# A change to a kernel

A Trainium2 kernel in Tile for eight cores. Each change is traced through the code before it is run; then its result is given, and at the end why.

## The inputs

From the reference program:

~~~python
kernel_name = 'mk_seq_postln_d1_jaxref_r8_49287e'
~~~

The reference program's inputs, by name, type and shape, before any split over the cores:

~~~text
L0_attn_hidden_states: bfloat16 [4, 512, 256]
L0_attn_w_qkv: bfloat16 [768, 256]
L0_attn_w_o: bfloat16 [256, 256]
L0_ffn_router_w: bfloat16 [256, 16]
L0_ffn_W1: bfloat16 [16, 256, 512]
L0_ffn_W2: bfloat16 [16, 512, 256]
~~~

## The kernel

This version passes the check below.

~~~python
import concourse.bass as bass
from concourse import mybir
AF = mybir.ActivationFunctionType
OP = mybir.AluOpType
BF = mybir.dt.bfloat16
F32 = mybir.dt.float32
AX = mybir.AxisListType
NH, NE, CAP, EPS = 16, 16, 64, 1e-5
def input_shard_spec():
    return {"L0_attn_hidden_states": (("core_a", "core_b"), None, None)}
def kernel(tc, ins, outs):
    nc = tc.nc
    x = ins["L0_attn_hidden_states"]
    wqkv, wo, rw = ins["L0_attn_w_qkv"], ins["L0_attn_w_o"], ins["L0_ffn_router_w"]
    W1, W2 = ins["L0_ffn_W1"], ins["L0_ffn_W2"]
    out = outs[0]
    PS = bass.MemoryType.PSUM
    from contextlib import ExitStack
    es = ExitStack()
    cst = es.enter_context(tc.tile_pool(name="cst", bufs=1))
    big = es.enter_context(tc.tile_pool(name="big", bufs=1))
    wk = es.enter_context(tc.tile_pool(name="wk", bufs=2))
    wq_sb = big.tile([128, 6, 256], BF, name="wq_sb")
    wq_v = wqkv.rearrange("(b p) h -> p b h", p=128)
    x_sb = big.tile([128, 4, 256], BF, name="x_sb")
    msk = cst.tile([128, 2], F32, name="msk")
    w1_sb = big.tile([128, NE, 2, 512], BF, name="w1_sb")
    w2_sb = big.tile([128, NE, 4, 256], BF, name="w2_sb")
    wo_sb = big.tile([128, 2, 256], BF, name="wo_sb")
    raug = cst.tile([128, 2, 17], BF, name="raug")
    nc.sync.dma_start(out=x_sb[:], in_=x[0].rearrange("(b p) h -> p b h", p=128))
    nc.scalar.dma_start(out=wq_sb[:, 0:4], in_=wq_v[:, 0:4])
    nc.sync.dma_start(out=wq_sb[:, 4:6], in_=wq_v[:, 4:6])
    nc.sync.dma_start(out=wo_sb[:], in_=wo.rearrange("(b p) h -> p b h", p=128))
    nc.sync.dma_start(out=raug[:, :, 0:16], in_=rw.rearrange("(b p) e -> p b e", p=128))
    for e0, e1 in ((0, 4), (4, 8), (8, 12), (12, 16)):
        nc.sync.dma_start(out=w1_sb[:, e0:e1], in_=W1[e0:e1].rearrange("e (b p) f -> p e b f", p=128))
    for e0, e1 in ((0, 4), (4, 8), (8, 12), (12, 14), (14, 16)):
        nc.sync.dma_start(out=w2_sb[:, e0:e1], in_=W2[e0:e1].rearrange("e (b p) f -> p e b f", p=128))
    hv = nc.vector.partition_id() % 2
    ha = nc.scalar.partition_id() % 2
    hp_ = nc.tensor.partition_id() % 2
    nc.scalar.preload_act_table(AF.Exp)
    warm = cst.tile([128, 512], BF, name="warm")
    nc.vector.memset(warm[:], 0.0)
    par = cst.tile([128, 2], F32, name="par")
    nc.vector.memset(par[:, 0:1], 0.0)
    nc.vector.memset(par[:, 1:2], 1.0)
    nc.vector.tensor_copy(msk[:, 0:1], par[:, bass.ds(hv, 1)])
    nc.vector.tensor_copy(msk[:, 1:2], par[:, bass.ds(1 - hv, 1)])
    ident = cst.tile([128, 128], BF, name="ident")
    nc.gpsimd.memset(ident[:], 1.0)
    nc.gpsimd.affine_select(out=ident[:], in_=ident[:], compare_op=OP.is_equal, fill=0.0, base=0,
                            pattern=[[-1, 128]], channel_multiplier=1)
    hmask = cst.tile([128, 8], F32, name="hmask")
    nc.gpsimd.memset(hmask[:], 0.25)
    nc.gpsimd.affine_select(out=hmask[:], in_=hmask[:], compare_op=OP.is_ge, fill=0.0, base=0,
                            pattern=[[-16, 8]], channel_multiplier=1)
    nc.gpsimd.affine_select(out=hmask[:], in_=hmask[:], compare_op=OP.is_ge, fill=0.0, base=15,
                            pattern=[[16, 8]], channel_multiplier=-1)
    causal = cst.tile([128, 128], BF, name="causal")
    nc.gpsimd.memset(causal[:], 1.0)
    nc.gpsimd.affine_select(out=causal[:], in_=causal[:], compare_op=OP.is_ge, fill=0.0, base=0,
                            pattern=[[1, 128]], channel_multiplier=-1)
    cbias = cst.tile([128, 4, 128], BF, name="cbias")
    nc.gpsimd.memset(cbias[:], 0.0)
    nc.gpsimd.affine_select(out=cbias[:], in_=cbias[:], compare_op=OP.is_ge, fill=-1e30, base=0,
                            pattern=[[0, 4], [1, 128]], channel_multiplier=-1)
    v_sb = big.tile([128, 4, NH, 17], BF, name="v_sb")
    nc.gpsimd.memset(v_sb[:, :, :, 16:17], 1.0)
    below = cst.tile([128, 128], BF, name="below")
    nc.gpsimd.memset(below[:], 1.0)
    nc.gpsimd.affine_select(out=below[:], in_=below[:], compare_op=OP.is_gt, fill=0.0, base=0,
                            pattern=[[1, 128]], channel_multiplier=-1)
    ones = cst.tile([128, 128], BF, name="ones")
    nc.gpsimd.memset(ones[:], 1.0)
    mhalf = cst.tile([128, 1], F32, name="mhalf")
    nc.gpsimd.memset(mhalf[:], -0.5)
    eps = cst.tile([128, 1], F32, name="eps")
    nc.gpsimd.memset(eps[:], EPS)
    nc.gpsimd.memset(raug[:, :, 16:17], 1.0 / 256)
    slotno = cst.tile([128, CAP, NE], BF, name="slotno")
    nc.gpsimd.iota(slotno[:], pattern=[[1, CAP], [0, NE]], base=-256, channel_multiplier=0,
                   allow_small_or_imprecise_dtypes=True)
    wT = big.tile([128, 2, 768], BF, name="wT")
    xT = big.tile([128, 4, 2, 128], BF, name="xT")
    woM = big.tile([128, 2, 273], BF, name="woM")
    qm = big.tile([128, 2, 8, 256], BF, name="qm")
    qs = big.tile([128, 2, 256], BF, name="qs")
    kT = big.tile([128, 2, 512], BF, name="kT")
    v5 = big.tile([128, 2, NH * 17], BF, name="v5")
    csum = cst.tile([128, 16], F32, name="csum")
    at = big.tile([128, 2, 256], BF, name="at")
    atT = big.tile([128, 2, 2, 128], BF, name="atT")
    x1h = big.tile([128, 2, 256], BF, name="x1h")
    sel = big.tile([128, 2, CAP, NE], BF, name="sel")
    selw = big.tile([128, 2, CAP, NE], BF, name="selw")
    selT = big.tile([128, 2, 8, 128], BF, name="selT")
    xsT = big.tile([128, 2, NE, CAP], BF, name="xsT")
    hT = big.tile([128, NE, 4, CAP], BF, name="hT")
    y_sb = big.tile([128, 8, 256], BF, name="y_sb")
    fin = [big.tile([128, 256], BF, name=f"fin{a}") for a in range(2)]
    every = [big.tile([128, 8, 256], BF, name=f"every{a}") for a in range(2)]
    top = cst.tile([128, 2, NE], BF, name="top")
    ET = mybir.EngineType
    order = tc.manual_schedule(engines={ET.PE, ET.Activation, ET.DVE, ET.Pool, ET.SP})
    es_m = ExitStack()
    es_m.enter_context(order)
    stack = ExitStack()
    psm = es.enter_context(tc.tile_pool(name="psm", bufs=2, space=PS, reuse_waits="tile"))
    ps = stack.enter_context(tc.tile_pool(name="ps0", bufs=6, space=PS, reuse_waits="tile"))
    def bank(dt=F32, tag="b", bufs=None):
        return (psm if tag == "m" else ps).tile([128, 512 if dt == F32 else 1024], dt, name=tag, tag=tag, bufs=bufs)
    def double():
        return ps.tile([128, 1024], F32, name="sc", tag="sc", bufs=2)
    vcopy = nc.vector.tensor_copy
    acopy = nc.scalar.copy
    def busy(n, t, cols=512):
        for _ in range(n):
            nc.tensor.matmul(t[:, 0:cols], lhsT=warm[:, 0:128], rhs=warm[:, 0:cols])
    def chunks(ap):
        return ap.rearrange("p d (b c) -> p d b c", c=128)
    def transposes(tv, src, blks):
        tv = tv.rearrange("p (d b c) -> p d b c", d=2, b=len(blks))
        for i, b in enumerate(blks):
            for d in range(2):
                nc.tensor.transpose(tv[:, d, i, :], src[:, b, d * 128:(d + 1) * 128], ident[:])
        return tv
    busy(6, bank())
    tx = bank(BF)
    for b in range(4):
        for d in range(2):
            c0 = (b * 2 + d) * 128
            nc.tensor.transpose(tx[:, c0:c0 + 128], x_sb[:, b, d * 128:(d + 1) * 128], ident[:])
    tw0 = transposes(bank(BF)[:, 0:512], wq_sb, [0, 2])
    tw1 = transposes(bank(BF)[:, 0:512], wq_sb, [1, 3])
    def slot(eng, s, off):
        eng(xT[:, s].rearrange("p d c -> p (d c)"), tx[:, bass.ds(off, 256)])
    slot(vcopy, 0, hv * 256)
    slot(vcopy, 1, 768 - hv * 256)
    vcopy(chunks(wT[:])[:, :, 0:3:2], tw0)
    slot(acopy, 2, 256 - ha * 256)
    slot(acopy, 3, 512 - ha * 512)
    acopy(chunks(wT[:])[:, :, 1:4:2], tw1)
    def q_project(t):
        q = bank()
        for d in range(2):
            nc.tensor.matmul(q[:, 0:256], lhsT=wT[:, d, t * 128:(t + 1) * 128], rhs=xT[:, 0:2, d, :],
                             start=(d == 0), stop=(d == 1))
        return q
    def k_project(t, s0, n):
        k = bank()
        for d in range(2):
            nc.tensor.matmul(k[:, 0:n * 128], lhsT=wT[:, d, 256 + t * 128:256 + (t + 1) * 128],
                             rhs=xT[:, s0:s0 + n, d, :], start=(d == 0), stop=(d == 1))
        return k
    def heads(t, js, eng):
        for j in js:
            eng.tensor_scalar(out=qm[:, t, j, :], in0=qs[:, t, :], scalar1=hmask[:, j:j + 1], scalar2=None,
                              op0=OP.mult)
    KB = {"AA": 0, "BA": 0, "BB": 128, "BC": 256, "55": 384}
    VB = {"AA": 0, "BA": 0, "BB": 1, "BC": 2}
    units = [("AA", 0), ("55", 0), ("AA", 1), ("55", 1), ("BB", 0), ("BA", 0), ("BC", 0), ("BB", 1), ("BA", 1),
             ("BC", 1)]
    started = [False, False]
    scs, pts = {}, {}
    def scores(u):
        kind, t = units[u]
        if u == 0:
            h0, h1 = bank(), bank()
            scs[u] = [h0[:], h1[:]]
            halves = scs[u]
        else:
            sc = double()
            scs[u] = [sc[:]]
            halves = [sc[:, 0:512], sc[:, 512:1024]]
        q0 = 128 - hp_ * 128 if kind == "55" else 0 if kind == "AA" else 128
        for g in range(2):
            nc.tensor.matmul(halves[g], lhsT=kT[:, t, KB[kind]:KB[kind] + 128],
                             rhs=qm[:, t, 4 * g:4 * g + 4, bass.ds(q0, 128)], start=True, stop=(kind != "AA"))
            if kind == "AA":
                nc.tensor.matmul(halves[g], lhsT=ident[:], rhs=cbias[:].rearrange("p j c -> p (j c)"),
                                 start=False, stop=True)
    def expo(u):
        pt = pts[u] = wk.tile([128, 8, 128], BF, name="pt", bufs=5)
        pf = pt[:].rearrange("p j c -> p (j c)")
        n = 1024 // len(scs[u])
        for i, piece in enumerate(scs[u]):
            nc.scalar.activation(pf[:, i * n:(i + 1) * n], piece, AF.Exp)
    def mask(u, eng):
        pt = pts[u]
        eng.tensor_tensor(out=pt[:], in0=pt[:], in1=causal[:, None, :].to_broadcast([128, 8, 128]), op=OP.mult)
    def pv(u, tiles=(0, 1)):
        kind, t = units[u]
        for a in tiles:
            if kind != "55" and a != (kind[0] == "B"):
                continue
            for j in range(8):
                hh = t * 8 + j
                v = v5[:, a, hh * 17:hh * 17 + 17] if kind == "55" else v_sb[:, VB[kind], hh, :]
                nc.tensor.matmul(o_ps[a][:, hh, :], lhsT=pts[u][:, j, :], rhs=v, start=not started[a],
                                 stop=(u == 3 + 6 * a), skip_group_check=True)
                started[a] = True
    q0 = q_project(0)
    vcopy(qs[:, 0, :], q0[:, 0:256])
    ka = k_project(0, 0, 2)
    acopy(kT[:, 0, 0:256], ka[:, 0:256])
    kb = k_project(0, 2, 2)
    q1 = q_project(1)
    heads(0, range(6), nc.vector)
    heads(0, (6, 7), nc.gpsimd)
    tv = transposes(bank(BF)[:, 0:512], wq_sb, [4, 5])
    scores(0)
    acopy(kT[:, 0, 256:512], kb[:, 0:256])
    k1 = k_project(1, 0, 4)
    acopy(chunks(wT[:])[:, :, 4:6], tv)
    expo(0)
    vcopy(qs[:, 1, :], q1[:, 0:256])
    acopy(kT[:, 1, :], k1[:])
    heads(1, range(5), nc.vector)
    heads(1, (5, 6, 7), nc.gpsimd)
    vps = []
    for g in range(2):
        v_ps = bank(tag="m")
        vps.append(v_ps)
        for i in range(2):
            for d in range(2):
                nc.tensor.matmul(v_ps[:, i * 256:(i + 1) * 256], lhsT=xT[:, 2 * g + i, d, :],
                                 rhs=wT[:, d, 512:768], start=(d == 0), stop=(d == 1))
    for g in range(2):
        vcopy(v_sb[:, 2 * g:2 * g + 2, :, 0:16], vps[g][:].rearrange("p (b h c) -> p b h c", b=2, h=NH))
    stack.close()
    ps = stack.enter_context(tc.tile_pool(name="ps1", bufs=2, space=PS, reuse_waits="tile"))
    scores(1)
    expo(1)
    for i in range(2):
        nc.vector.tensor_scalar(out=v5[:, i, :], in0=v_sb[:, 3].rearrange("p h c -> p (h c)"),
                                scalar1=msk[:, i:i + 1], scalar2=None, op0=OP.mult)
    scores(2)
    expo(2)
    o_ps = [ps.tile([128, NH, 17], F32, name="o", tag="o") for i in range(2)]
    pv(0)
    scores(3)
    expo(3)
    pv(1)
    tv = transposes(bank(BF, "m")[:, 0:512], wo_sb, [0, 1])
    vcopy(chunks(woM[:, :, 0:256]), tv)
    m_ps = bank(tag="m")
    for t in range(2):
        for o in range(2):
            nc.tensor.matmul(m_ps[:, t * 17:(t + 1) * 17], lhsT=wo_sb[:, o, t * 128:(t + 1) * 128],
                             rhs=raug[:, o, :], start=(o == 0), stop=(o == 1))
    for o in range(2):
        nc.tensor.matmul(m_ps[:, 64:80], lhsT=ones[:], rhs=raug[:, o, 0:16], start=(o == 0), stop=(o == 1))
    vcopy(woM[:, :, 256:273], m_ps[:, 0:34].rearrange("p (t c) -> p t c", t=2))
    vcopy(csum[:], m_ps[:, 64:80])
    def stats(src):
        st = wk.tile([128, 6], F32, name="st")
        nc.vector.bn_stats(st[:], src)
        mv = wk.tile([128, 2], F32, name="mv")
        nc.vector.bn_aggr(mv[:], st[:])
        rstd = wk.tile([128, 1], F32, name="rstd", bufs=4)
        ve = wk.tile([128, 1], F32, name="ve")
        nc.vector.tensor_scalar_add(ve[:], mv[:, 1:2], EPS)
        nc.gpsimd.tensor_tensor(out=rstd[:], in0=ve[:], in1=mhalf[:], op=OP.pow)
        return mv, rstd
    def shift(mv, rstd):
        nb = wk.tile([128, 1], F32, name="nb", bufs=4)
        nc.vector.scalar_tensor_tensor(out=nb[:], in0=mv[:, 0:1], scalar=-1.0, in1=rstd[:], op0=OP.mult, op1=OP.mult)
        return nb
    def attn_out(a, t):
        rec = wk.tile([128, 8, 1], F32, name="rec")
        nc.vector.reciprocal(rec[:], o_ps[a][:, t * 8:t * 8 + 8, 16:17])
        nc.vector.tensor_tensor(out=at[:, a, t * 128:(t + 1) * 128].rearrange("p (h c) -> p h c", h=8),
                                in0=o_ps[a][:, t * 8:t * 8 + 8, 0:16], in1=rec[:].to_broadcast([128, 8, 16]),
                                op=OP.mult)
    def attn_turn(a, t):
        tp = bank(BF, "m")
        nc.tensor.transpose(tp[:, 0:128], at[:, a, t * 128:(t + 1) * 128], ident[:])
        vcopy(atT[:, a, t, :], tp[:, 0:128])
    def base(a):
        mm = bank(tag='m')
        blk = 3 - hp_ if a else hp_
        nc.tensor.matmul(mm[:, 0:256], lhsT=ident[:], rhs=x_sb[:, bass.ds(blk, 1), :], start=True, stop=False,
                         skip_group_check=True)
        for d in range(2):
            nc.tensor.matmul(mm[:, 256:273], lhsT=xT[:, a, d, :], rhs=raug[:, d, :], start=False, stop=False,
                             skip_group_check=True)
        return mm
    def oproj(a, t, mm):
        nc.tensor.matmul(mm[:, 0:273], lhsT=atT[:, a, t, :], rhs=woM[:, t, :], start=False, stop=(t == 1),
                         skip_group_check=True)
    def route(a, mm):
        lg = wk.tile([128, NE], F32, name="lg")
        v8 = wk.tile([128, 8], F32, name="v8")
        mv, rstd = stats(mm[:, 0:256])
        nc.vector.scalar_tensor_tensor(out=lg[:], in0=csum[:], scalar=mm[:, 272:273], in1=mm[:, 256:272],
                                       op0=OP.mult, op1=OP.subtract, reverse1=True)
        nc.vector.max(v8[:], lg[:])
        nc.vector.tensor_scalar(out=top[:, a, :], in0=lg[:], scalar1=v8[:, 1:2], scalar2=None, op0=OP.is_ge)
        g = wk.tile([128, 2], F32, name="g")
        nc.vector.tensor_tensor(out=g[:, 0:1], in0=v8[:, 0:1], in1=v8[:, 1:2], op=OP.subtract)
        return dict(lg=lg, v8=v8, rstd=rstd, mv=mv, g=g)
    def rank(a, st):
        rp = bank(tag="m")
        if a:
            nc.tensor.matmul(rp[:, 0:16], lhsT=ones[:], rhs=top[:, 0, :], start=True, stop=False)
        nc.tensor.matmul(rp[:, 0:16], lhsT=below[:], rhs=top[:, a, :], start=(a == 0), stop=True)
        rr = st["rr"] = wk.tile([128, NE], BF, name="rr")
        nc.vector.scalar_tensor_tensor(out=rr[:], in0=top[:, a, :], scalar=-256.0, in1=rp[:, 0:16],
                                       op0=OP.mult, op1=OP.add)
    def select(a, st, g):
        e = slice(g * 8, g * 8 + 8)
        nc.vector.tensor_tensor(out=sel[:, a, :, e], in0=slotno[:, :, e],
                                in1=st["rr"][:, None, e].to_broadcast([128, CAP, 8]), op=OP.is_equal)
    def normed(a, mm, st, eng):
        if eng is nc.scalar:
            nb = shift(st["mv"], st["rstd"])
            nc.scalar.activation(x1h[:, a, :], mm[:, 0:256], AF.Identity, bias=nb[:], scale=st["rstd"][:])
        else:
            nc.vector.tensor_scalar(out=x1h[:, a, :], in0=mm[:, 0:256], scalar1=st["mv"][:, 0:1],
                                    scalar2=st["rstd"][:], op0=OP.subtract, op1=OP.mult)
    def weigh(a, st):
        g, v8, lg = st["g"], st["v8"], st["lg"]
        nc.vector.tensor_tensor(out=g[:, 0:1], in0=g[:, 0:1], in1=st["rstd"][:], op=OP.mult)
        nc.scalar.activation(g[:, 0:1], g[:, 0:1], AF.Tanh, scale=0.5)
        nc.vector.tensor_scalar(out=g[:, 1:2], in0=g[:, 0:1], scalar1=-0.5, scalar2=0.5, op0=OP.mult, op1=OP.add)
        wt = wk.tile([128, NE], F32, name="wt")
        nc.vector.tensor_scalar(out=wt[:], in0=lg[:], scalar1=v8[:, 0:1], scalar2=g[:, 0:1],
                                op0=OP.is_ge, op1=OP.mult)
        wb = wk.tile([128, NE], BF, name="wb")
        nc.vector.scalar_tensor_tensor(out=wb[:], in0=top[:, a, :], scalar=g[:, 1:2], in1=wt[:],
                                       op0=OP.mult, op1=OP.add)
        nc.vector.tensor_tensor(out=selw[:, a], in0=sel[:, a], in1=wb[:, None, :].to_broadcast([128, CAP, NE]),
                                op=OP.mult)
    def turn(a, tp, eng):
        for pr in range(8):
            for i in range(2):
                nc.tensor.transpose(tp[i * 64:(i + 1) * 64, pr * 128:(pr + 1) * 128], selw[:, a, :, 2 * pr + i],
                                    ident[:])
        eng(selT[:, a].rearrange("p q t -> p (q t)"), tp[:])
    scores(4)
    attn_out(0, 0)
    pv(2)
    pv(3)
    expo(4)
    attn_out(0, 1)
    mask(4, nc.vector)
    scores(5)
    attn_turn(0, 0)
    attn_turn(0, 1)
    expo(5)
    mmA = base(0)
    oproj(0, 0, mmA)
    oproj(0, 1, mmA)
    pv(4)
    scores(6)
    expo(6)
    stA = route(0, mmA)
    pv(5)
    scores(7)
    expo(7)
    rank(0, stA)
    select(0, stA, 0)
    select(0, stA, 1)
    mask(7, nc.vector)
    normed(0, mmA, stA, nc.vector)
    pv(6)
    scores(8)
    expo(8)
    attn_out(1, 0)
    mmB = base(1)
    pv(7)
    scores(9)
    weigh(0, stA)
    expo(9)
    nc.scalar.preload_act_table(AF.Silu)
    attn_turn(1, 0)
    oproj(1, 0, mmB)
    pv(8)
    pv(9)
    attn_out(1, 1)
    attn_turn(1, 1)
    oproj(1, 1, mmB)
    stB = route(1, mmB)
    stack.close()
    ps = stack.enter_context(tc.tile_pool(name="ps2", bufs=6, space=PS, reuse_waits="tile"))
    gp = [bank() for g in range(4)]
    def gather(g, a):
        for d in range(2):
            nc.tensor.matmul(gp[2 * g + d][:], lhsT=x1h[:, a, d * 128:(d + 1) * 128],
                             rhs=sel[:, a, :, 8 * g:8 * g + 8].rearrange("p c e -> p e c"),
                             start=(a == 0), stop=(a == 1))
    gather(0, 0)
    rank(1, stB)
    gather(1, 0)
    select(1, stB, 0)
    normed(1, mmB, stB, nc.scalar)
    select(1, stB, 1)
    turn(0, bank(BF), acopy)
    for g in range(2):
        gather(g, 1)
        for d in range(2):
            (acopy if d == 0 else vcopy)(xsT[:, d, 8 * g:8 * g + 8, :].rearrange("p e c -> p (e c)"),
                                         gp[2 * g + d][:])
    weigh(1, stB)
    def up(pr):
        hp = bank()
        for i in range(2):
            e = pr * 2 + i
            for f in range(4):
                c0 = (i * 4 + f) * CAP
                for d in range(2):
                    nc.tensor.matmul(hp[:, c0:c0 + CAP], lhsT=w1_sb[:, e, d, f * 128:(f + 1) * 128],
                                     rhs=xsT[:, d, e, :], start=(d == 0), stop=(d == 1))
        nc.scalar.activation(hT[:, 2 * pr:2 * pr + 2].rearrange("p e f c -> p (e f c)"), hp[:], AF.Silu)
    def down(pr):
        yp = bank()
        for f in range(4):
            for i in range(2):
                nc.tensor.matmul(yp[i * 64:(i + 1) * 64, 0:256],
                                 lhsT=hT[:, pr * 2 + i, f, :], rhs=w2_sb[:, pr * 2 + i, f, :],
                                 start=(f == 0), stop=(f == 3), skip_group_check=True)
        (vcopy if pr % 2 else acopy)(y_sb[:, pr, :], yp[:, 0:256])
    for pr in range(8):
        up(pr)
    turn(1, bank(BF), vcopy)
    nc.scalar.preload_act_table(AF.Sqrt)
    for pr in range(8):
        down(pr)
    mvs = []
    for a in range(2):
        cp = bank()
        nc.tensor.matmul(cp[:, 0:256], lhsT=ident[:], rhs=x1h[:, a, :], start=True, stop=False)
        for pr in range(8):
            nc.tensor.matmul(cp[:, 0:256], lhsT=selT[:, a, pr, :], rhs=y_sb[:, pr, :], start=False, stop=(pr == 7))
        st = wk.tile([128, 6], F32, name="st")
        nc.vector.bn_stats(st[:], cp[:, 0:256])
        mv = wk.tile([128, 2], F32, name="mv")
        nc.vector.bn_aggr(mv[:], st[:])
        sd = wk.tile([128, 2], F32, name="sd")
        nc.scalar.activation(sd[:, 0:1], mv[:, 1:2], AF.Sqrt, bias=eps[:])
        nc.vector.reciprocal(sd[:, 1:2], sd[:, 0:1])
        nc.vector.tensor_scalar(out=fin[a][:], in0=cp[:, 0:256], scalar1=mv[:, 0:1], scalar2=sd[:, 1:2],
                                op0=OP.subtract, op1=OP.mult)
    es_m.close()
    with tc.collective(replica_groups=[list(range(8))], shared_outs=[e[:] for e in every], sems=2) as cc:
        for a in range(2):
            n = cc.remote_dma_broadcast_einops(every[a][:], fin[a][:], remote_sem=cc.sems[a], repeat="R p f -> S p R f")
        for a in range(2):
            cc.wait_inc(cc.sems[a], n, acquire=[every[a][:]])
    for a in range(2):
        ev = every[a][:].rearrange("p (b h) f -> p b h f", h=2)
        for hh in range(2):
            blk = hh if a == 0 else 3 - hh
            eng = nc.sync if hh == 0 else nc.scalar
            eng.dma_start(out=out[:, blk * 128:(blk + 1) * 128, :].rearrange("b p f -> p b f"), in_=ev[:, :, hh, :])
    stack.close()
    es.close()
~~~

## The check

Each version is built for the chip and then run in the instruction-level simulator with its race detector on. The run must end, and the outputs must be finite and agree with the reference within bounds. A version can fail by a data race, a semaphore race, a deadlock, NaN or inf, wrong values, a read of memory that it has not written, or a refusal by the build. The simulator fills memory that was never written with NaN and refuses most reads of bytes that still belong to an earlier tile. Tile gives a tile its slot at its first write; tiles of one tag take their slots in the order in which the code first writes them, while other ready work may be reordered; a deadlock over slots is found when the kernel is built. The race detector takes semaphore waits and drains, with what follows from them, as order. Queue order serves between TensorE's matmuls and transposes, except in the row-tile case below; on another engine it does not order a compute instruction's write after an earlier compute instruction's read, whatever the distance. It also counts as data races, when nothing orders them, two engines on one PSUM bank and 32-partition quadrant, reads included; two matmuls from different row tiles of one tiling mode into one bank and quadrant; and two Pool instructions in which different Q7 cores both read or both write the same 16 partitions, the cores being counted from each operand's start partition. A wait on an engine's compute instruction covers its earlier compute instructions. Most reads of SBUF or PSUM bytes last written under another tensor's name are refused, padding included.

## Change 1, to the kernel above

~~~diff
--- before.py
+++ after.py
@@ -149,7 +149,7 @@
                              start=(d == 0), stop=(d == 1))
         return q
     def k_project(t, s0, n):
-        k = bank()
+        k = bank(tag="m" if t else "b")
         for d in range(2):
             nc.tensor.matmul(k[:, 0:n * 128], lhsT=wT[:, d, 256 + t * 128:256 + (t + 1) * 128],
                              rhs=xT[:, s0:s0 + n, d, :], start=(d == 0), stop=(d == 1))
@@ -162,7 +162,7 @@
     VB = {"AA": 0, "BA": 0, "BB": 1, "BC": 2}
     units = [("AA", 0), ("55", 0), ("AA", 1), ("55", 1), ("BB", 0), ("BA", 0), ("BC", 0), ("BB", 1), ("BA", 1),
              ("BC", 1)]
-    started = [False, False]
+    started = set()
     scs, pts = {}, {}
     def scores(u):
         kind, t = units[u]
@@ -182,7 +182,7 @@
                 nc.tensor.matmul(halves[g], lhsT=ident[:], rhs=cbias[:].rearrange("p j c -> p (j c)"),
                                  start=False, stop=True)
     def expo(u):
-        pt = pts[u] = wk.tile([128, 8, 128], BF, name="pt", bufs=5)
+        pt = pts[u] = wk.tile([128, 8, 128], BF, name="pt", bufs=6)
         pf = pt[:].rearrange("p j c -> p (j c)")
         n = 1024 // len(scs[u])
         for i, piece in enumerate(scs[u]):
@@ -195,30 +195,35 @@
         for a in tiles:
             if kind != "55" and a != (kind[0] == "B"):
                 continue
+            o = outs_ps[a, t]
             for j in range(8):
                 hh = t * 8 + j
                 v = v5[:, a, hh * 17:hh * 17 + 17] if kind == "55" else v_sb[:, VB[kind], hh, :]
-                nc.tensor.matmul(o_ps[a][:, hh, :], lhsT=pts[u][:, j, :], rhs=v, start=not started[a],
-                                 stop=(u == 3 + 6 * a), skip_group_check=True)
-                started[a] = True
+                nc.tensor.matmul(o[:, hh, :], lhsT=pts[u][:, j, :], rhs=v, start=id(o) not in started,
+                                 stop=(j == 7), skip_group_check=True)
+                started.add(id(o))
     q0 = q_project(0)
     vcopy(qs[:, 0, :], q0[:, 0:256])
+    for j in (6, 7):
+        nc.scalar.mul(qm[:, 0, j, :], q0[:, 0:256], hmask[:, j:j + 1])
     ka = k_project(0, 0, 2)
     acopy(kT[:, 0, 0:256], ka[:, 0:256])
     kb = k_project(0, 2, 2)
     q1 = q_project(1)
     heads(0, range(6), nc.vector)
-    heads(0, (6, 7), nc.gpsimd)
     tv = transposes(bank(BF)[:, 0:512], wq_sb, [4, 5])
+    k1 = k_project(1, 0, 4)
     scores(0)
     acopy(kT[:, 0, 256:512], kb[:, 0:256])
-    k1 = k_project(1, 0, 4)
-    acopy(chunks(wT[:])[:, :, 4:6], tv)
     expo(0)
     vcopy(qs[:, 1, :], q1[:, 0:256])
+    acopy(chunks(wT[:])[:, :, 4:6], tv)
+    stack.close()
+    ps = stack.enter_context(tc.tile_pool(name="ps1", bufs=2, space=PS, reuse_waits="tile"))
+    scores(1)
+    expo(1)
+    heads(1, range(8), nc.vector)
     acopy(kT[:, 1, :], k1[:])
-    heads(1, range(5), nc.vector)
-    heads(1, (5, 6, 7), nc.gpsimd)
     vps = []
     for g in range(2):
         v_ps = bank(tag="m")
@@ -227,21 +232,19 @@
             for d in range(2):
                 nc.tensor.matmul(v_ps[:, i * 256:(i + 1) * 256], lhsT=xT[:, 2 * g + i, d, :],
                                  rhs=wT[:, d, 512:768], start=(d == 0), stop=(d == 1))
+    scores(2)
+    expo(2)
     for g in range(2):
         vcopy(v_sb[:, 2 * g:2 * g + 2, :, 0:16], vps[g][:].rearrange("p (b h c) -> p b h c", b=2, h=NH))
-    stack.close()
-    ps = stack.enter_context(tc.tile_pool(name="ps1", bufs=2, space=PS, reuse_waits="tile"))
-    scores(1)
-    expo(1)
     for i in range(2):
         nc.vector.tensor_scalar(out=v5[:, i, :], in0=v_sb[:, 3].rearrange("p h c -> p (h c)"),
                                 scalar1=msk[:, i:i + 1], scalar2=None, op0=OP.mult)
-    scores(2)
-    expo(2)
-    o_ps = [ps.tile([128, NH, 17], F32, name="o", tag="o") for i in range(2)]
-    pv(0)
+    oA = ps.tile([128, NH, 17], F32, name="o", tag="o")
+    oB0 = ps.tile([128, NH, 17], F32, name="o", tag="o")
+    outs_ps = {(0, 0): oA, (0, 1): oA, (1, 0): oB0}
     scores(3)
     expo(3)
+    pv(0)
     pv(1)
     tv = transposes(bank(BF, "m")[:, 0:512], wo_sb, [0, 1])
     vcopy(chunks(woM[:, :, 0:256]), tv)
@@ -268,16 +271,18 @@
         nb = wk.tile([128, 1], F32, name="nb", bufs=4)
         nc.vector.scalar_tensor_tensor(out=nb[:], in0=mv[:, 0:1], scalar=-1.0, in1=rstd[:], op0=OP.mult, op1=OP.mult)
         return nb
-    def attn_out(a, t):
-        rec = wk.tile([128, 8, 1], F32, name="rec")
-        nc.vector.reciprocal(rec[:], o_ps[a][:, t * 8:t * 8 + 8, 16:17])
-        nc.vector.tensor_tensor(out=at[:, a, t * 128:(t + 1) * 128].rearrange("p (h c) -> p h c", h=8),
-                                in0=o_ps[a][:, t * 8:t * 8 + 8, 0:16], in1=rec[:].to_broadcast([128, 8, 16]),
+    def attn_out(a, t0, n):
+        o = outs_ps[a, t0]
+        rec = wk.tile([128, 8 * n, 1], F32, name="rec")
+        nc.vector.reciprocal(rec[:], o[:, t0 * 8:t0 * 8 + 8 * n, 16:17])
+        nc.vector.tensor_tensor(out=at[:, a, t0 * 128:(t0 + n) * 128].rearrange("p (h c) -> p h c", c=16),
+                                in0=o[:, t0 * 8:t0 * 8 + 8 * n, 0:16], in1=rec[:].to_broadcast([128, 8 * n, 16]),
                                 op=OP.mult)
-    def attn_turn(a, t):
+    def attn_turn(a, t0, n):
         tp = bank(BF, "m")
-        nc.tensor.transpose(tp[:, 0:128], at[:, a, t * 128:(t + 1) * 128], ident[:])
-        vcopy(atT[:, a, t, :], tp[:, 0:128])
+        for t in range(t0, t0 + n):
+            nc.tensor.transpose(tp[:, t * 128:(t + 1) * 128], at[:, a, t * 128:(t + 1) * 128], ident[:])
+        vcopy(atT[:, a, t0:t0 + n, :].rearrange("p t c -> p (t c)"), tp[:, t0 * 128:(t0 + n) * 128])
     def base(a):
         mm = bank(tag='m')
         blk = 3 - hp_ if a else hp_
@@ -340,47 +345,49 @@
                                     ident[:])
         eng(selT[:, a].rearrange("p q t -> p (q t)"), tp[:])
     scores(4)
-    attn_out(0, 0)
+    expo(4)
     pv(2)
-    pv(3)
-    expo(4)
-    attn_out(0, 1)
+    pv(3, (0,))
+    attn_out(0, 0, 2)
+    scores(5)
+    expo(5)
+    attn_turn(0, 0, 2)
     mask(4, nc.vector)
-    scores(5)
-    attn_turn(0, 0)
-    attn_turn(0, 1)
-    expo(5)
+    scores(6)
+    expo(6)
     mmA = base(0)
     oproj(0, 0, mmA)
     oproj(0, 1, mmA)
     pv(4)
-    scores(6)
-    expo(6)
+    pv(5)
     stA = route(0, mmA)
-    pv(5)
     scores(7)
     expo(7)
     rank(0, stA)
+    pv(6)
+    outs_ps[1, 1] = ps.tile([128, NH, 17], F32, name="o", tag="o")
     select(0, stA, 0)
     select(0, stA, 1)
     mask(7, nc.vector)
-    normed(0, mmA, stA, nc.vector)
-    pv(6)
     scores(8)
     expo(8)
-    attn_out(1, 0)
-    mmB = base(1)
+    attn_out(1, 0, 1)
+    normed(0, mmA, stA, nc.vector)
+    pv(3, (1,))
     pv(7)
     scores(9)
+    mmB = base(1)
+    attn_turn(1, 0, 1)
     weigh(0, stA)
     expo(9)
     nc.scalar.preload_act_table(AF.Silu)
-    attn_turn(1, 0)
     oproj(1, 0, mmB)
     pv(8)
+    tpA = bank(BF, "m")
     pv(9)
-    attn_out(1, 1)
-    attn_turn(1, 1)
+    attn_out(1, 1, 1)
+    turn(0, tpA, acopy)
+    attn_turn(1, 1, 1)
     oproj(1, 1, mmB)
     stB = route(1, mmB)
     stack.close()
@@ -392,12 +399,11 @@
                              rhs=sel[:, a, :, 8 * g:8 * g + 8].rearrange("p c e -> p e c"),
                              start=(a == 0), stop=(a == 1))
     gather(0, 0)
+    normed(1, mmB, stB, nc.scalar)
     rank(1, stB)
     gather(1, 0)
     select(1, stB, 0)
-    normed(1, mmB, stB, nc.scalar)
     select(1, stB, 1)
-    turn(0, bank(BF), acopy)
     for g in range(2):
         gather(g, 1)
         for d in range(2):
@@ -428,9 +434,10 @@
     nc.scalar.preload_act_table(AF.Sqrt)
     for pr in range(8):
         down(pr)
-    mvs = []
+    cps = []
     for a in range(2):
         cp = bank()
+        cps.append(cp)
         nc.tensor.matmul(cp[:, 0:256], lhsT=ident[:], rhs=x1h[:, a, :], start=True, stop=False)
         for pr in range(8):
             nc.tensor.matmul(cp[:, 0:256], lhsT=selT[:, a, pr, :], rhs=y_sb[:, pr, :], start=False, stop=(pr == 7))
@@ -441,8 +448,12 @@
         sd = wk.tile([128, 2], F32, name="sd")
         nc.scalar.activation(sd[:, 0:1], mv[:, 1:2], AF.Sqrt, bias=eps[:])
         nc.vector.reciprocal(sd[:, 1:2], sd[:, 0:1])
-        nc.vector.tensor_scalar(out=fin[a][:], in0=cp[:, 0:256], scalar1=mv[:, 0:1], scalar2=sd[:, 1:2],
-                                op0=OP.subtract, op1=OP.mult)
+        if a == 0:
+            nb = shift(mv, sd[:, 1:2])
+            nc.scalar.activation(fin[a][:], cp[:, 0:256], AF.Identity, bias=nb[:], scale=sd[:, 1:2])
+        else:
+            nc.vector.tensor_scalar(out=fin[a][:], in0=cp[:, 0:256], scalar1=mv[:, 0:1], scalar2=sd[:, 1:2],
+                                    op0=OP.subtract, op1=OP.mult)
     es_m.close()
     with tc.collective(replica_groups=[list(range(8))], shared_outs=[e[:] for e in every], sems=2) as cc:
         for a in range(2):
~~~

### Trace

1. The diff in order.
 - `k_project`: `k1` takes psm tag "m" (2 slots) instead of ps0 "b".
 - `started` becomes a set of `id(o)`; `pt` goes from 5 to 6 slots.
 - `pv`: picks `outs_ps[a, t]`, with `stop=(j == 7)`.
 - Head: two `nc.scalar.mul` read `q0` into `qm[:, 0, 6:8]`; the Pool heads go; `k1` moves before `scores(0)`; the `wT[4:6]` copy moves after `expo(0)`; ps0 closes earlier; `scores(1)`, `scores(2)` move around the V projection.
 - `o_ps` becomes `oA`, `oB0` and a third tile, tag "o", 2 slots.
 - `attn_out`, `attn_turn` take `t0, n`.
 - The middle is reordered; `turn(0)` uses an "m" tile `tpA`.
 - `normed(1)` moves before `rank(1)`; `mvs` gives way to `cps`; `fin[0]` is written by ScalarE.

2. `nc.scalar.mul(qm[:, 0, j, :], q0[:, 0:256], hmask[:, j:j + 1])`. Is it legal and equal in value? The Trainium skill says ACTIVATE takes a per-partition [128,1] scale and ScalarE reads PSUM. The output is bf16 SBUF, 256 columns. `hmask` holds 0.25 or 0, so scaling before or after the bf16 rounding gives the same number. `hmask` is filled on Pool under that name much earlier. `vcopy(qs[:, 0, :], q0...)` reads the same bank from VectorE, but Tile serializes two engines on one bank of one tensor. Heads 0-5 on VectorE and 6-7 on ScalarE fill all eight.

3. ps0 slots, tag "b", six: busy, tx, tw0, tw1, q0, ka; then kb, q1, tv, h0, h1 reuse the first five. h1 needs q0's readers: the `qs` copy and the two muls, all issued before `scores(0)`. ps1 then needs 2x2 banks for "sc" and 2 for "o", six in all, plus 2 of psm: eight. The last ps0 readers are `expo(0)`, `vcopy(qs[:, 1, :])` and the `wT[4:6]` copy; all precede `scores(1)` in code, and none waits for it.

4. Does `k1` in "m" block the V projection? ScalarE runs expo(0), wT copy, expo(1), kT[1] copy. PE runs scores(1), vps0, vps1, scores(2). vps0 takes the second slot; vps1 waits for the kT[1] copy, which waits for expo(1), which waits for scores(1), earlier on PE. No cycle. `scores(1)` is ("55", 0): it needs `kT[:, 0, 384:512]`, copied before `expo(0)`, and `qm[:, 0]`. `scores(2)` is ("AA", 1) and comes after `heads(1, range(8), nc.vector)` and the kT[1] copy.

5. The rest of "m": tv, m_ps, tp(0), mmA, rpA, mmB, tp(1,0), tpA, tp(1,1), rpB.
 - tv and m_ps need vps0 and vps1 released by the `v_sb` copies, which VectorE runs before.
 - rpA: mmA is live, tp(0) was freed by its `vcopy`.
 - mmB: rpA is freed by `rr`, and mmA by `normed(0)`, whichever comes first.
 - tp(1,0): mmB is live, the other slot becomes free.
 - tpA: takes tp(1,0)'s slot after its copy; its first write is in `turn(0, tpA, acopy)`, after `pv(9)` and before tp(1,1), matching code order.
 - tp(1,1): mmB is live until `normed(1)`, so it needs tpA freed by the ScalarE `acopy`. That follows expo(9) and the Silu preload; expo(9) needs scores(9), long before on PE.
 - rpB: takes tp(1,1)'s slot.
 Would strict rotation give tpA the slot of mmB? Slots come from a free pool, so the freed one is taken. Closed.

6. `pt`, six slots: expo(6) needs pv(0), expo(7) pv(1), expo(8) pv(2), expo(9) pv(4), since pt3 is held until `pv(3, (1,))`. `pv(4)` precedes `scores(9)` on PE, so expo(9) is not circular. Growth is 2048 bytes per partition against a total near 160 KiB.

7. "o" tiles of 16*17*4 = 1088 bytes, one bank each.
 - pv(0), ("AA", 0): a=1 is skipped before the lookup; oA first matmul has start, which clears the bank's bits.
 - pv(1): adds to oA heads 0-7; first on oB0 has start.
 - pv(2): oA heads 8-15 without start; bits are clear, so the first write overwrites. `pv(3, (0,))` adds.
 - The third tile is entered in `outs_ps[1, 1]` before `pv(3, (1,))`, whose hh=8 matmul has start. Its slot is oA's, after `attn_out(0, 0, 2)` on VectorE, issued earlier and dependent only on pv(3, (0,)).
 - oB0 receives units 1, 4, 5, 6; `attn_out(1, 0, 1)` follows pv(6). Third: 3, 7, 8, 9; `attn_out(1, 1, 1)` follows pv(9) and reads only heads 8-15, so the unwritten columns 0-135 are untouched.
 The ids stay distinct because the dictionary holds every tile. The Trainium skill says `last_mm` has no observable effect on hardware, and these matmuls carry `skip_group_check=True`, so `stop` at j=7 alone changes nothing.

8. `attn_out(0, 0, 2)`: `at` is 256 wide, split as 16 heads of 16; `rec` is [128, 16, 1]. `attn_turn(0, 0, 2)` transposes to columns 0-127 and 128-255 and copies 256. `attn_turn(1, 1, 1)` writes and reads columns 128-255 only. Shapes agree.

9. Middle order for a cycle. VectorE: attn_out(0), tp copy, mask(4), route(0), rr, selects, mask(7), attn_out(1,0), normed(0), tp(1,0) copy, weigh(0). PE: pv(4) after mask(4); rank(0) after route; pv(6); scores(8); pv(3b); pv(7) after mask(7); scores(9); mmB; transpose. ScalarE: expo(8), Tanh of `weigh`, expo(9). Tanh waits for VectorE past the tp(1,0) copy, which waits for PE past scores(9), which needs expo(7) only; pv(7) needs mask(7) only. expo(9) then frees pv(9). It runs forward.

10. `turn(0)` reads `selw[:, 0]`, written in `weigh(0)` on VectorE before; all 128 partitions and 1024 bf16 columns of tpA are filled by 16 transposes before the copy. `normed(1)` reads mmB before rpB; `gather(1, 1)` and the residual come later than x1h[:, 1].

11. `shift(mv, sd[:, 1:2])`: `rstd[:]` re-slices an AP, which is ordinary indexing. nb = -mean*rstd, and Identity gives cp*rstd + nb, the same normalization. `nb` has 4 slots and this is its second use. Identity is filler present in every activation set, so after Sqrt it needs no other table. cp is read by VectorE then ScalarE through nb and sd dependencies.

12. No fault was met. The riskiest new access is tpA and tp(1,1) sharing the one "m" slot beside live mmB; `turn(0, tpA, acopy)` placed before `attn_turn(1, 1, 1)`, with expo(9) already satisfiable, closes it. The forecast is a pass, with residual risk in slot ordering.

Verdict before the run: it passes the check (chance of passing: 86 in 100).

### Result

The version passed the check.

## Why change 1 passed

A near version deadlocked:

~~~text
concourse.bass_interp.DeadlockException: Deadlock detected!
Core 0, ins I-271, BassTilePoolBoundary (release boundary of pool ps0) from kernel.py::221 deadlocked waiting for instruction I-288, InstTensorCopy from kernel.py::226 to complete in instruction I-271
Core 0, ins I-271, BassTilePoolBoundary (release boundary of pool ps0) from kernel.py::221 deadlocked waiting for instruction I-942, BassTileRelease from test.py::544 to start in instruction I-271
Core 0, ins I-272, BassTilePoolBoundary (alloc boundary of pool ps1) from kernel.py::222 deadlocked waiting for instruction I-271, BassTilePoolBoundary (release boundary of pool ps0) from kernel.py::221 to start in instruction I-272
[cut]
~~~

From that version to this one:

~~~diff
--- before.py
+++ after.py
@@ -150,5 +150,5 @@
         return q
     def k_project(t, s0, n):
-        k = bank()
+        k = bank(tag="m" if t else "b")
         for d in range(2):
             nc.tensor.matmul(k[:, 0:n * 128], lhsT=wT[:, d, 256 + t * 128:256 + (t + 1) * 128],
~~~

The easiest break is at `stack.close()` for `ps0`, which the change moves ahead of `acopy(kT[:, 1, :], k1[:])`. In the near version `k_project` still takes `k = bank()`, so `k1` sits in `ps0`.

The message says the release boundary of `ps0` waits for I-288, the InstTensorCopy at kernel.py::226, and the alloc boundary of `ps1` waits for that release. Counting from the close at 221, line 226 is the `kT[:, 1, :]` copy, the late reader of `k1`. On the Activation queue that copy follows `expo(1)`, which reads what `scores(1)` writes into a `ps1` tile, and no `ps1` tile exists before the alloc boundary. The cycle is closed. The printed message is cut before the Activation link, so that link comes from the code.

The line that prevents it is `k = bank(tag="m" if t else "b")`: `k1` lives in `psm`, which stays open. The last readers of `ps0` are then `expo(0)`, the `qs[:, 1, :]` copy and the `wT` copy, all before `scores(1)`. In the earlier passing kernel, the close came after the `k1` copy and both `v_sb` copies.

The deciding rule, shown by the message and code: a pool's release waits for every reader of its tiles, so no reader may depend on the next pool where that pool takes the same banks, as `ps1` takes those of `ps0` here.

On a chip. No chip run of this version is shown, and a pass in the simulator leaves that open.

The trace in hindsight. The forecast was right. Steps 3 and 4 decide it: step 3 lists the last `ps0` readers, all ahead of `scores(1)`, and step 4 runs the chain from vps1 through the kT[1] copy and `expo(1)` to `scores(1)` and finds no cycle. Step 12 names tpA as the riskiest access, while the near run shows the tighter spot was `k1` against the `ps0` close. The total in step 6 is an estimate with no sum, and step 5's "Slots come from a free pool" carries the tpA argument. The pass shows that the tag "m" order and the two "o" slots build without deadlock.

To carry over. When a change moves a pool's close earlier, list every reader of that pool's tiles and check that none sits on its engine's queue behind work that uses the pool opened next.
